# A change to a kernel

A Trainium2 kernel in raw Bass. Each change is traced through the code before it is run; then its result is given, and at the end why.

## The inputs

The reference program's inputs, by name, type and shape:

~~~text
x: float32 [2048, 256]
adj: float32 [2048, 2048]
L0_gnn_weight: float32 [256, 256]
L0_gnn_bias: float32 [256]
L0_gnn_node_w: float32 [256, 1]
L0_gnn_edge_w: float32 [256, 256]
L1_gnn_W_sa: float32 [256, 256]
L1_gnn_a_sa: float32 [1, 512]
L1_gnn_W_gcnb: float32 [256, 256]
L1_gnn_b_gcnb: float32 [256]
L1_gnn_Wa: float32 [1, 512]
L1_gnn_ba: float32 [1]
L1_gnn_Wb: float32 [1, 512]
L1_gnn_bb: float32 [1]
L2_gnn_weight: float32 [256, 256]
L3_gnn_W1: float32 [256, 512]
L3_gnn_b1: float32 [512]
L3_gnn_W2: float32 [512, 512]
L3_gnn_b2: float32 [512]
L3_gnn_W3: float32 [512, 256]
L3_gnn_b3: float32 [256]
~~~

## The kernel

This version passes the check below. Parts that the changes do not touch are left out, as marked.

~~~python
from contextlib import ExitStack
import numpy as np
import concourse.bass as bass
from concourse import mybir
F32 = mybir.dt.float32
F32R = mybir.dt.float32r
BF16 = mybir.dt.bfloat16
F16 = mybir.dt.float16
ALU = mybir.AluOpType
ACT = mybir.ActivationFunctionType
AX_X = mybir.AxisListType.X
RMAX = bass.bass_isa.ReduceOp.max
RADD = bass.bass_isa.ReduceOp.add
HI, LO = 0, 1
class Chain:
    def __init__(self, eng, sem):
        self.eng, self.sem, self.base, self.n = eng, sem, 0, 0
    def link(self, ins):
        ins.then_inc(self.sem, 1)
# ... lines 20 to 29 left out
        eng.wait_ge(sem, value)
def pause(eng, turns):
    eng.sem_inc(turns, 1)
def tile(tensor, t):
    return tensor[:, bass.ds(t, 1), :].rearrange("p a d -> p (a d)")
def build(nc, x_in, adj_in, w0_in, b0_in, node_in, edge_in, wsa_in, asa_in, wg_in, bg_in,
          wa_in, ba_in, wb_in, bb_in, wl2_in, W1_in, b1_in, W2_in, b2_in, W3_in, b3_in, out):
    N, D = x_in.shape
    HID = W1_in.shape[1]
    P = 128
    T = N // P
    KD = D // P
    KH = HID // P
    CB = 512
    B = N // CB
    TB = CB // P
    HALF = N // 2
    BIG = 2.0 ** 53
    FAR = 1.0e38
    EPS = 1e-5
    SLOPE = 0.01
    XS = 2048.0
    TOP = 16384.0
    RE = 6
    DEEP = RE // 2
# ... lines 55 to 61 stand in the diff
    ROW_BANK = (2, 3, 0, 1)
    P0 = [(what, b, f) for what, b in (("turn", 0), ("turn", 1), ("h", 0), ("turn", 2), ("h", 1), ("turn", 3), ("h", 2),
                                       ("h", 3)) for f in range(KD)]
    P0_SUP = len(P0)
    P0_GROUPS = P0_SUP + T
    TURNS, GROUP, KEPT = T // 2, 4 * KD * P, 3
    LATER_LOADED = {9: 4}
    PLACES = 75
    SUMMED = {t: t - 2 if t < TB - 1 else t - 3 for t in range(2, T) if t != TB - 1}
    HIGH_ROUND = {T - 4: range(0, 2), T - 3: range(2, 6), T - 2: range(6, 10)}
    LOW_ROUND = {T - 2: range(0, 4), T - 1: range(4, 9)}
    TURN_BANK = (4, 5, 6, 6, 6, 7, 6, 6)
    AGG_EARLY = 8
    AGG_FIRST = (2, 2, 1, 1, 1, 1)
    assert HID == CB and N == 2 * 8 * P
    def kept_banks(t):
        return range(max(TB, t + 1) // TB, B) if t < T - 1 else ()
    def banks_kept(t, last):
        return sum(len(kept_banks(r)) for r in range(t)) + sum(c <= last for c in kept_banks(t))
    def kept_places():
        until, first_at = [0] * PLACES, {}
        for r in range(T - 1):
            for c in kept_banks(r):
                tiles = range(max(TB * c, r + 1), TB * c + TB)
                at = next(s for s in range(PLACES) if len(until[s:s + len(tiles)]) == len(tiles)
                          and all(last <= r for last in until[s:s + len(tiles)]))
                until[at:at + len(tiles)] = tiles
# ... lines 89 to 99 left out
    with ctx:
# ... lines 101 to 106 left out
        before = ExitStack()
# ... lines 108 to 111 left out
        before = ExitStack()
# ... lines 113 to 118 left out
        before = ExitStack()
# ... lines 120 to 156 left out
        def rows_at(k, last):
            return sum(ROW_AT[t] == k for t in range(TB, last + 1))
        wlf = in_room(0, KD, D)
        W2f = in_room(0, KH, HID)
        W3f = in_room(0, KH, D)
        ob = in_room(KH * D, 2, D)
# ... lines 163 to 195 left out
        agg = pair(lay123, "agg", [P, KD, CB])
        lay1 = ExitStack()
        H = pair(lay1, "H", [P, T, D + 2])
# ... lines 199 to 210 left out
        lay1.close()
        lay23 = ExitStack()
        hf = sb(lay23, "hf", [P, 2, CB])
        hh = pair(lay23, "hh", [P, KH, CB])
        b1c = sb(lay23, "b1c", [P, KH])
        b2c = sb(lay23, "b2c", [P, KH])
        w12 = ExitStack()
        W1s = pair(w12, "W1s", [P, KD, HID])
        W2s = pair(w12, "W2s", [P, KH, HID])
        W1f = sb(w12, "W1f", [P, KD, HID])
        w12.close()
        w3 = ExitStack()
        W3s = pair(w3, "W3s", [P, KH, D])
        F = sb(w3, "F", [P, T, D])
        w3.close()
        sb(lay23, "gap", [P, (3 * KD + 2 * KH) * HID])
        wl2 = ExitStack()
        wls = pair(wl2, "wls", [P, KD, D])
        wl2.close()
        G = sb(lay23, "G", [P, T + AHEAD, HID])
        lay23.close()
        lay123.close()
        ps = ctx.enter_context(nc.psum_tensor("ps", [P, 8, CB], F32))
        def bank(n, cols=CB):
            return ps[:, n, 0:cols]
        def agg_bank(layer, b, f):
            return 4 + f + (2 * (b % 2) if layer else 0)
        def bank16(n):
            return ps[:, n, :].bitcast(F16)
        def turned16(t, part, k):
            q = (t % 2 * 2 + part) * KD + k
            return xT16[:, t // 2 % KEPT, q * P:(q + 1) * P]
        def adj(b, jt):
            return adjT[:, bass.ds(b, 1), jt, :].rearrange("p a c -> p (a c)")
        def g16(t, part, c0=0, cols=HID):
            slot = t if t < STORED else t + AHEAD
            return G[:, slot, :].bitcast(F16)[:, part * HID + c0:part * HID + c0 + cols]
        f16 = x16[:, :, :, :].rearrange("p a t d -> p (a t d)").rearrange("p (t c) -> p t c", t=T)
        x_first, x_landed = sem("x_first"), [sem(f"x_landed{c}") for c in range(B)]
        we_landed, we_ready = sem("we_landed"), sem("we_ready")
        w0_landed, adj_landed = sem("w0_landed"), [sem(f"adj_landed{k}") for k in range(AB)]
        bias1_landed = sem("bias1_landed")
        wt1_landed, wt2_landed = sem("wt1_landed"), sem("wt2_landed")
        wh_landed, w3_landed = sem("wh_landed"), sem("w3_landed")
        const_ready = sem("const_ready")
        w_ready = sem("w_ready")
        wp_hi, wp_ready = sem("wp_hi"), sem("wp_ready")
        p0_mm, p0_hi, p0_lo = sem("p0_mm"), sem("p0_hi"), sem("p0_lo")
        node_max, node_gmax, node_neg = sem("node_max"), sem("node_gmax"), sem("node_neg")
        node_exp, node_sum = sem("node_exp"), sem("node_sum")
        s_kept, row0_placed = sem("s_kept"), sem("row0_placed")
        e_mm, e_read, e_maxed = sem("e_mm"), sem("e_read"), sem("e_maxed")
        adjT_landed = [sem(f"adjT_landed{k}") for k in range(AB)]
        row_landed, row_turned = ([sem(f"{name}{k}") for k in range(2)] for name in ("row_landed", "row_turned"))
# ... lines 265 to 275 left out
        agg_mm, agg_hi, agg_lo = sem("agg_mm"), sem("agg_hi"), sem("agg_lo")
# ... lines 277 to 286 left out
        o2_mm, relu_ready, y2_ready = sem("o2_mm"), sem("relu_ready"), sem("y2_ready")
        h_mm, h_f, h_lo = sem("h_mm"), sem("h_f"), sem("h_lo")
        r_mm, r_copied, r_maxed = sem("r_mm"), sem("r_copied"), sem("r_maxed")
# ... lines 290 to 293 left out
        CREDITS = {"act": ((h_f, 2), (r_copied, 2), (relu_ready, TB)), "dve": ((h_lo, 2), (r_maxed, 2), (y2_ready, 2))}
# ... lines 295 to 297 left out
        def _(sp):
            x_tiles = x_in.rearrange("(t p) d -> p t d", p=P)
            sp.dma_start(x[:, 0:2, :], x_tiles[:, 0:2, :]).then_inc(x_first, 16)
            for c in range(B):
                tiles = slice(TB * c if c else 2, TB * c + TB)
                sp.dma_start(x[:, tiles, :], x_tiles[:, tiles, :]).then_inc(x_landed[c], 16)
# ... lines 304 to 361 left out
        def _(pool):
# ... lines 363 to 411 left out
            def conv_high(t):
                pool.wait_ge(y_normed, t + 1)
                nc.gpsimd.tensor_scalar(x16[:, HI, t, :], x[:, t, :], XS, None, ALU.mult).then_inc(conv_hi, 1)
# ... lines 415 to 463 left out
            own.link(nc.gpsimd.tensor_copy(W3s[HI][:, :, :], W3f[:, :, :]))
            nc.gpsimd.tensor_tensor(W3s[LO][:, :, :], W3f[:, :, :], W3s[HI][:, :, :].bitcast(F32), ALU.subtract) \
# ... lines 466 to 482 left out
        def _(pe):
            mm = nc.tensor.matmul
            def project(to, s, cols, w, width, tiles=None):
                tiles = tiles or range(KD)
                for k in tiles:
                    for a, b in ((HI, HI), (HI, LO), (LO, HI)):
                        ins = mm(to, s[a][:, k, cols], w[b][:, k, 0:width],
                                 start=(k == 0 and (a, b) == (HI, HI)),
                                 stop=(k == tiles[-1] and a == LO))
                return ins
            pe.wait_ge(const_ready, 3)
            def group0(n):
                if n >= 4:
                    pe.wait_ge(p0_lo, n - 3)
                to = 4 + n % 4
                if n < P0_SUP:
                    what, b, f = P0[n]
                    if what == "turn":
                        for k in range(TB):
                            if k % 2 == 0:
                                pe.wait_ge(x_landed[b] if b or k else x_first, 16)
                            ins = nc.tensor.transpose(ps[:, to, k * P:(k + 1) * P],
                                                      x[:, b * TB + k, f * P:(f + 1) * P], ident[:, :])
                    else:
                        pe.wait_ge(we_ready, 1)
                        pe.wait_ge(p0_lo, P0.index(("turn", b, KD - 1)) + 1)
                        for k in range(KD):
                            for p, q in ((HI, HI), (HI, LO), (LO, HI)):
                                ins = mm(bank(to), wes[p][:, k, f * P:(f + 1) * P], xT0[q][:, k, b * CB:(b + 1) * CB],
                                         start=(k == 0 and (p, q) == (HI, HI)), stop=(k == KD - 1 and p == LO))
                else:
                    t = n - P0_SUP
                    pe.wait_ge(w_ready, 1)
                    ins = project(bank(to, D + 2), xT0, slice(t * P, (t + 1) * P), w0s, D + 2)
                ins.then_inc(p0_mm, 1)
            def scores(t):
# ... lines 519 to 522 left out
                for c in range(B):
# ... lines 524 to 527 left out
                    for m in range(TB * c, min(own, TB * c + TB)):
                        ins = nc.tensor.transpose(ps[:, c, (m - TB * c) * P:(m - TB * c + 1) * P],
                                                  kept[:, kept_at(m, t), :], ident[:, :])
                    first, last = max(own, TB * c), TB * c + TB
                    for k in range(KD) if first < last else ():
                        for p, q in ((HI, HI), (HI, LO), (LO, HI)):
                            ins = mm(ps[:, c, (first - TB * c) * P:CB],
                                     hT[p][:, k, t * P:(t + 1) * P], hT[q][:, k, first * P:last * P],
                                     start=(k == 0 and (p, q) == (HI, HI)), stop=(k == KD - 1 and p == LO))
                    ins.then_inc(e_mm, 1)
            def weighted(t):
# ... lines 539 to 542 left out
                for jt in range(T):
                    if t == 0 and jt % TB == 0:
                        pe.wait_ge(sup_lo, jt // TB + 1)
                    for part, c0 in ((HI, 0), (HI, D), (LO, 0)):
                        ins = mm(bank(6 + u, D), PT(part, t)[:, jt, :], sup[:, jt, c0:c0 + D],
                                 start=(jt == 0 and (part, c0) == (HI, 0)), stop=(jt == T - 1 and part == LO))
                ins.then_inc(pv_mm, 1)
# ... lines 550 to 556 left out
            for t in range(2, T):
                scores(t)
                if t == 6:
                    pe.wait_ge(wsmax_ready, 1)
                    nc.tensor.transpose(bank(4, P), gw[:, 0:1].to_broadcast([P, P]), ident[:, :]).then_inc(wsmax_all, 1)
                if t in SUMMED:
                    weighted(SUMMED[t])
            def turn16(g):
                to = TURN_BANK[g]
# ... lines 566 to 572 left out
                if to in TURN_BANK[:g]:
                    pe.wait_ge(t16_read, max(n for n in range(g) if TURN_BANK[n] == to) + 1)
                for i in range(2):
                    for part in (HI, LO):
                        for k in range(KD):
                            q = (2 * i + part) * KD + k
                            ins = nc.tensor.transpose(bank16(to)[:, q * P:(q + 1) * P],
                                                      x16[:, part, 2 * g + i, k * P:(k + 1) * P], identb[:, :])
                ins.then_inc(t16_mm, 1)
            def project16(g):
# ... lines 583 to 590 left out
                for t in (2 * g, 2 * g + 1):
                    for k in range(KD):
                        for p, q in ((HI, HI), (HI, LO), (LO, HI)):
                            ins = mm(bank(t % 4, D + 4), turned16(t, p, k), w16[:, q, k, :],
                                     start=(k == 0 and (p, q) == (HI, HI)), stop=(k == KD - 1 and p == LO))
                ins.then_inc(p1_mm, 1)
            def left_row(b):
# ... lines 598 to 604 left out
                for k in range(TB):
                    ins = nc.tensor.transpose(ps[:, 6 if b == 2 else 7, k * P:(k + 1) * P],
                                              ex[:, b * TB + k, 1:2].to_broadcast([P, P]), ident[:, :])
                ins.then_inc(sl_mm, 1)
            def aggregate_tiles(layer, b, f, jts):
                for jt in jts:
                    if jt == 0:
                        n = layer * B + b
# ... lines 613 to 616 left out
                    if f == 0 and isinstance(b, int) and b == 0:
                        pe.wait_ge(conv_lo, layer * T + jt + 1)
                    for part in (HI, LO):
                        ins = mm(bank(agg_bank(layer, b, f)), x16[:, part, jt, f * P:(f + 1) * P],
                                 adj(b, jt), start=(jt == 0 and part == HI),
                                 stop=(jt == T - 1 and part == LO))
                    if jt == T - 1:
                        ins.then_inc(agg_mm, 1)
            def aggregate(layer, b, f):
                aggregate_tiles(layer, b, f, range(T))
# ... lines 627 to 649 left out
            def attend(b, pair):
                pe.wait_ge(es_lo, b * PAIRS + pair + 1)
                for jt in (2 * pair, 2 * pair + 1):
                    for k in range(TB):
                        if jt == 0 and b:
                            pe.wait_ge(z_ready, (b - 1) * TB + k + 1)
                        for p, q in ((HI, HI), (HI, LO), (LO, HI)):
                            ins = mm(bank(k, D + 2), es[p][:, (b * T + jt) % RE, k * P:(k + 1) * P], H[q][:, jt, :],
                                     start=(jt == 0 and (p, q) == (HI, HI)), stop=(jt == T - 1 and p == LO))
                ins.then_inc(e_used, 1)
            def neighbours(b):
                pe.wait_ge(agg_lo, (b + 1) * KD)
                for k in range(TB):
                    project(bank(G_BANK[k], D + 2), agg, slice(k * P, (k + 1) * P), wgs, D + 2).then_inc(g_mm, 1)
            def block1(b):
                first, tiles = (0, AGG_TILES) if b else (AGG_EARLY, AGG_FIRST)
                wait_from(pe, g_ev, b * TB)
                if b:
                    for k in range(2):
                        pe.wait_ge(row_turned[k], 16 * rows_at(k, b * TB + TB - 1))
                for pair in range(PAIRS):
                    if pair < len(tiles):
                        for jt in range(first, first + tiles[pair]):
                            for f in range(KD):
                                aggregate_tiles(0, b, f, (jt,))
                        first += tiles[pair]
                    if b == 0 and pair == 0:
                        left_row(2)
                        left_row(3)
                        pe.wait_ge(H_ready, 2)
                        pe.wait_ge(p1_lo, T)
                    attend(b, pair)
                    if pair == len(tiles) - 1:
                        if b == 0:
                            pe.wait_ge(sl_read, B)
                        neighbours(b)
# ... lines 686 to 694 stand in the diff
                    project(bank(k, D), agg, slice(k * P, (k + 1) * P), wls, D).then_inc(o2_mm, 1)
            pe.wait_ge(diag_added, TB)
            for jt in range(T):
                for f in range(KD):
                    aggregate_tiles(1, 0, f, (jt,))
# ... lines 700 to 707 stand in the diff
                pe.wait_ge(agg_lo, (2 * B + b + 1) * KD)
                for o in range(KH):
                    pe.wait_ge(h_f, 2 + b * KH + o - 1)
                    for k in range(KD):
                        for p, q in ((HI, HI), (HI, LO), (LO, HI)):
                            ins = mm(bank(o % 2), W1s[p][:, k, o * P:(o + 1) * P], agg[q][:, k, :],
                                     start=(k == 0 and (p, q) == (HI, HI)), stop=(k == KD - 1 and p == LO))
                    ins.then_inc(h_mm, 1)
            def rows(b, ws, width, last=False, uncounted=0, tiles=range(TB)):
                for k in tiles:
                    n = b * TB + k
                    if last and k >= 2:
                        pe.wait_ge(h_f, 2 + (b + 1) * KH)
                    else:
                        pe.wait_ge(r_copied, 2 + n - 1 - uncounted)
                    to = ROW_BANK[k] if last else 2 + k % 2
                    for o in range(KH):
                        if k == 0:
                            pe.wait_ge(h_lo, 2 + b * KH + o + 1)
                        for p, q in ((HI, HI), (HI, LO), (LO, HI)):
                            ins = mm(bank(to, width), hh[p][:, o, k * P:(k + 1) * P], ws[q][:, o, :],
                                     start=(o == 0 and (p, q) == (HI, HI)), stop=(o == KH - 1 and p == LO))
                    ins.then_inc(r_mm, 1)
            pe.wait_ge(diag_gone, TB)
            for jt in range(T):
# ... lines 733 to 735 left out
            for b in range(1, B):
# ... lines 737 to 739 left out
                rows(b - 1, W2s, HID, tiles=range(TB - (b == B - 1)))
                aggregate(2, b, 1)
            rows(B - 2, W2s, HID, tiles=(TB - 1,))
            hidden1(B - 1)
            rows(B - 1, W2s, HID, last=True)
            pe.drain().then_inc(h1_done, 1)
            def hidden2(b, o):
                pe.wait_ge(h_f, 2 + (B + b - 1) * KH + o + 1)
                for jt in range(T):
                    for part in (HI, LO):
                        ins = mm(bank(4 + o), g16(jt, part, o * P, P), adj(b, jt),
                                 start=(jt == 0 and part == HI), stop=(jt == T - 1 and part == LO))
                ins.then_inc(h_mm, 1)
            for i, jt in enumerate(ORDER):
                pe.wait_ge(c3_lo, i + 1)
                for o in range(KH):
                    for part in (HI, LO):
                        ins = mm(bank(4 + o), g16(jt, part, o * P, P), adj(0, jt),
                                 start=(i == 0 and part == HI), stop=(i == T - 1 and part == LO))
                    if i == T - 1:
                        ins.then_inc(h_mm, 1)
            pe.wait_ge(wp_ready, 3)
            with pe.Fori(1, B) as b:
                hidden2(b, 0)
# ... lines 764 to 770 stand in the diff
                for k in range(TB):
                    for part in (HI, LO):
                        ins = mm(bank(4 + k, D), adjT[:, 0, jt, k * P:(k + 1) * P], f16[:, jt, part * D:part * D + D],
                                 start=(i == 0 and part == HI), stop=(i == T - 1 and part == LO))
                    if i == T - 1:
                        ins.then_inc(o3_mm, 1)
            def out3(b, k):
                if not isinstance(b, int):
                    pe.wait_ge(o3_read, TB * b + k - TB + 1)
                for jt in range(T):
                    for part in (HI, LO):
                        ins = mm(bank(k, D), adjT[:, bass.ds(b, 1), jt, k * P:(k + 1) * P].rearrange("p a c -> p (a c)"),
                                 f16[:, jt, part * D:part * D + D], start=(jt == 0 and part == HI),
                                 stop=(jt == T - 1 and part == LO))
                ins.then_inc(o3_mm, 1)
            for k in range(TB):
                out3(1, k)
            with pe.Fori(2, B) as b:
                for k in range(TB):
                    out3(b, k)
        @block.scalar
        def _(act):
            own = Chain(act, act_own)
            for s, n in CREDITS["act"]:
                act.sem_inc(s, n)
            run = nc.scalar.activation
            def group0(n):
                act.wait_ge(p0_mm, n + 1)
                if n < P0_SUP:
                    what, b, f = P0[n]
                    to = (xT0 if what == "turn" else hT)[HI][:, f, b * CB:(b + 1) * CB]
                    run(to, bank(4 + n % 4), ACT.Copy).then_inc(p0_hi, 1)
                else:
                    run(supf[:, n - P0_SUP, :], bank(4 + n % 4, D), ACT.Copy).then_inc(p0_hi, 1)
            def make_fill(t):
# ... lines 806 to 808 left out
                run(fill[:, t % 2, :], adjb[:, t % AB, :], ACT.Copy, scale=BIG, bias=-BIG,
                    accum_out=deg[:, t:t + 1]).then_inc(fill_ready, 1)
            def keep_row(t):
                for c in kept_banks(t):
# ... lines 813 to 815 left out
                    to = kept[:, at:at + TB * c + TB - first, :].rearrange("p a b -> p (a b)")
                    run(to if t else em[:, 1, c * CB:c * CB + CB], ps[:, c, (first - TB * c) * P:CB], ACT.Copy) \
                        .then_inc(s_kept, 1)
            def place_row0():
                act.wait_ge(s_kept, banks_kept(1, -1))
                act.wait_ge(p0_mm, P0_GROUPS)
                run(kept[:, 0:T - TB, :].rearrange("p a b -> p (a b)"), em[:, 1, CB:N], ACT.Copy).then_inc(row0_placed, 1)
            def exp_row(t):
                act.wait_ge(e_maxed, t + 1)
                run(em[:, t % 2, :], em[:, t % 2, :], ACT.Exp, bias=negm[:, t:t + 1], accum_out=Z[:, t:t + 1]) \
                    .then_inc(exp_done, 1)
            def p_high(t):
                wait_from(act, PT_landed[HI], 16 * t)
                act.wait_ge(exp_done, t + 1)
                for h in range(2):
                    cols = slice(h * HALF, (h + 1) * HALF)
                    if t:
                        act.wait_ge(p_lo, 2 * t - 1 + h)
                    run(ph[:, cols], em[:, t % 2, cols], ACT.Copy, scale=TOP).then_inc(p_hi, 1)
# ... lines 835 to 850 left out
            run(nl[:, :], nl[:, :], ACT.Exp, bias=nst[:, 2:3], accum_out=nst[:, 3:4]).then_inc(node_exp, 1)
            act.wait_ge(scale_ready, 1)
            for c in range(TB):
                part0 = slice(c * T // TB, (c + 1) * T // TB)
                run(sup[:, part0, 0:D], supf[:, part0, :], ACT.Copy, scale=g1[:, 2:3]).then_inc(sup_hi, 1)
            def conv_high(tiles):
                for t in tiles:
# ... lines 858 to 860 left out
                    run(x16[:, HI, t, :], x[:, t, :], ACT.Copy, scale=XS).then_inc(conv_hi, 1)
# ... lines 862 to 868 left out
                if t + 1 < T:
                    make_fill(t + 1)
                if t + 1 == TB - 1:
                    keep_row(t + 1)
                exp_row(t)
                p_high(t)
                conv_high(HIGH_ROUND.get(t, ()))
            conv_high(range(10, 13))
            def turned_read(g):
                act.wait_ge(t16_mm, g + 1)
                act.wait_ge(e_read, 2 * T)
                if g >= KEPT:
                    act.wait_ge(p1_mm, g - KEPT + 1)
                run(xT16[:, g % KEPT, :], bank16(TURN_BANK[g]), ACT.Copy).then_inc(t16_read, 1)
            def projected(g):
                act.wait_ge(p1_mm, g + 1)
                two, at = slice(2 * g, 2 * g + 2), 2 * (g % 2)
                own.link(run(vj[:, two, :], ps[:, at:at + 2, D:D + 1], ACT.Exp, scale=gw[:, 4:5]))
                for i in range(2):
                    t = 2 * g + i
                    run(H[HI][:, t, 0:D], bank(at + i, D), ACT.Copy, scale=vj[:, t, :]).then_inc(p1_hi, 1)
            def column(first, last):
                run(H[HI][:, first:last, D:D + 1], vj[:, first:last, :], ACT.Copy).then_inc(H_ready, 1)
            def left_row(b):
                act.wait_ge(sl_mm, b + 1)
                run(slrow[:, b * CB:(b + 1) * CB], bank(6 if b == 2 else 7), ACT.Copy).then_inc(sl_read, 1)
            def agg_high(layer, b, f):
                act.wait_ge(agg_mm, (layer * B + b) * KD + f + 1)
                run(agg[HI][:, f, :], bank(agg_bank(layer, b, f)), ACT.Copy, scale=1.0 / XS).then_inc(agg_hi, 1)
            def edge_exp(b, pair):
                n, s = b * PAIRS + pair, slice(2 * (b * PAIRS + pair) % RE, 2 * (b * PAIRS + pair) % RE + 2)
                act.wait_ge(tm_ready, 2 * (n + 1))
                wait_from(act, e_used, n + 1 - DEEP)
                own.link(run(es[HI][:, s, :], tm[:, s, :], ACT.Exp, scale=SLOPE - 1.0))
                run(tm[:, s, :], tm[:, s, :], ACT.Exp, scale=SLOPE - 1.0).then_inc(ef_ready, 1)
            def gates(b):
                act.wait_ge(g_ev, (b + 1) * TB)
                run(gate[:, :, :], gate[:, :, :], ACT.Tanh, scale=0.5).then_inc(gate_tanh, 1)
            def gated(b):
                act.wait_ge(gate_ready, b + 1)
                for k in range(TB):
                    run(g4[:, k, :], g4[:, k, :], ACT.Copy, scale=gate[:, k, 1:2]).then_inc(gated_ready, 1)
            def sigmoid(b, k):
                m = b * TB + k
                act.wait_ge(z_ready, m + 1)
                own.link(run(z[:, k, :], z[:, k, :], ACT.Tanh, scale=0.5))
                act.wait_ge(y_normed, T + m - 1)
                run(y[:, k % 2, :], z[:, k, :], ACT.Copy, scale=0.5, bias=0.5).then_inc(sig_ready, 1)
            def conv_high(layer, t, scale):
                act.wait_ge(y_normed, layer * T + t + 1)
                run(x16[:, HI, t, :], x[:, t, :], ACT.Copy, scale=scale).then_inc(conv_hi, 1)
            def block1(b):
                for pair in range(DEEP, PAIRS):
                    if b and pair - DEEP < TB:
                        sigmoid(b - 1, pair - DEEP)
                    edge_exp(b, pair)
                    if pair == 6:
# ... lines 926 to 949 left out
            left_row(1)
            edge_exp(0, 1)
            left_row(2)
            left_row(3)
            act.wait_ge(ex_ready, 1)
            run(wi[:, :], ex[:, :, 1], ACT.Exp, scale=SLOPE).then_inc(w_exp, 1)
            edge_exp(0, 2)
            for b in range(B):
                block1(b)
            for t in range(2 * TB, T - TB):
                conv_high(1, t, dsc[:, t:t + 1])
            sigmoid(B - 1, 0)
            sigmoid(B - 1, 1)
            sigmoid(B - 1, 2)
            conv_high(1, T - 4, dsc[:, T - 4:T - 3])
            sigmoid(B - 1, 3)
            for t in range(T - 3, T):
                conv_high(1, t, dsc[:, t:t + 1])
            act.drain().then_inc(l1_done, 1)
            def relu2(b, tiles=range(TB)):
                for k in tiles:
                    n = b * TB + k
                    act.wait_ge(o2_mm, n + 1)
                    act.wait_ge(y2_ready, 2 + n - 1)
                    run(xb[:, k % 2, :], bank(k, D), ACT.Relu, scale=dinv[:, bass.ds(n, 1)]).then_inc(relu_ready, 1)
# ... lines 975 to 983 stand in the diff
                for t in range(3 * k, 3 * k + 3):
                    conv_high(2, t, XS)
            for t in range(T - TB, T):
                conv_high(2, t, XS)
            act.wait_ge(wh_landed, 80)
            for f, s in ((W1f[:, :, :], W1s), (W2f, W2s)):
                run(s[HI][:, :, :], f, ACT.Copy).then_inc(wp_hi, 1)
            act.drain().then_inc(l2_done, 1)
            act.wait_ge(l2_done, 4)
            act.wait_ge(wh_landed, 80)
            def hidden(b, o, frm, bias, scale):
                n = b * KH + o
                act.wait_ge(h_mm, n + 1)
                run(hh[HI][:, o, :], bank(frm), ACT.Relu, bias=bias[:, o:o + 1], scale=scale)
                act.wait_ge(r_maxed, 2 + n - 1)
                run(hf[:, o % 2, :], bank(frm), ACT.Relu, bias=bias[:, o:o + 1], scale=scale).then_inc(h_f, 1)
            def rows(b, to, first, width, tiles=range(TB)):
                for k in tiles:
                    act.wait_ge(r_mm, b * TB + k + 1)
                    run(tile(to, b * TB + k + first), bank(2 + k % 2, width), ACT.Copy).then_inc(r_copied, 1)
            def mid(b):
                for o in range(KH):
                    hidden(b, o, o % 2, b1c, 1.0)
                rows(b, G, AHEAD, HID, range(TB - (b == B - 2)))
            agg_high(2, 0, 0)
# ... lines 1009 to 1013 left out
            rows(B - 2, G, AHEAD, HID, (TB - 1,))
            for o in range(KH):
                hidden(B - 1, o, o % 2, b1c, 1.0)
            act.wait_ge(scale_ready, 2)
            for jt in ORDER:
                if jt >= STORED:
                    act.wait_ge(r_mm, jt + 1)
                    frm = bank(ROW_BANK[jt - STORED], HID)
# ... lines 1022 to 1025 left out
                run(g16(jt, HI), frm, ACT.Copy, scale=g1[:, 2:3]).then_inc(c3_hi, 1)
            act.drain().then_inc(h1_done, 1)
            act.wait_ge(h1_done, 4)
            for o in range(KH):
                hidden(B, o, 4 + o, b2c, g1[:, 3:4])
            with act.Fori(1, B) as b:
                rows(B + b - 1, F, -B * TB, D)
                for o in range(KH):
                    hidden(B + b, o, 4 + o, b2c, g1[:, 3:4])
            act.wait_ge(scale_ready, 3)
            for jt in ORDER:
                if jt >= STORED:
                    act.wait_ge(r_mm, T + jt + 1)
                    frm = bank(ROW_BANK[jt - STORED], D)
                else:
                    frm = F[:, jt, :]
                run(f16[:, jt, 0:D], frm, ACT.Copy, scale=g1[:, 2:3]).then_inc(c3_hi, 1)
            act.drain().then_inc(h2_done, 1)
        @block.vector
        def _(dve):
# ... lines 1046 to 1048 left out
            tt, stt, ts = nc.vector.tensor_tensor, nc.vector.scalar_tensor_tensor, nc.vector.tensor_scalar
# ... lines 1050 to 1052 left out
            def low(to, frm, high):
                return tt(to, frm, high.bitcast(F32), ALU.subtract)
            def normed(m, u, to):
                dve.wait_ge(rstd_ready, m + 1)
                ts(to, y[:, u, :], mv[:, u, 0:1], rstd[:, u, 1:2], ALU.subtract, ALU.mult).then_inc(y_normed, 1)
# ... lines 1058 to 1066 left out
            for n, (what, b, f) in enumerate(P0):
# ... lines 1068 to 1073 left out
                parts, cols = (xT0 if what == "turn" else hT), slice(b * CB, (b + 1) * CB)
                low(parts[LO][:, f, cols], bank(4 + n % 4), parts[HI][:, f, cols]).then_inc(p0_lo, 1)
# ... lines 1076 to 1079 left out
            def masked_max(t, u, h):
# ... lines 1081 to 1084 left out
                cols = slice(h * HALF, (h + 1) * HALF)
                nc.vector.tensor_tensor_reduce(out=em[:, u, cols], in0=banks, in1=fill[:, t % 2, cols], scale=1.0,
                                               scalar=-3.0e38, op0=ALU.add, op1=ALU.max,
                                               accum_out=mx[:, u, h:h + 1]).then_inc(e_read, 1)
            def p_low(t, u):
                wait_from(dve, PT_landed[LO], 16 * t)
                for h in range(2):
                    dve.wait_ge(p_hi, 2 * t + h + 1)
                    cols = slice(h * HALF, (h + 1) * HALF)
                    stt(pl[:, cols], em[:, u, cols], TOP, ph[:, cols], ALU.mult, ALU.subtract).then_inc(p_lo, 1)
            def final0(t, u):
# ... lines 1096 to 1101 left out
                stt(y[:, u, :], bank(6 + u, D), rowf[:, u, 2:3], xb[:, u, :], ALU.mult, ALU.add).then_inc(pv_read, 1)
# ... lines 1103 to 1112 left out
            def weight_products():
                dve.wait_ge(wt1_landed, 7 * 16)
                for k in range(KD):
                    for g, c in ((0, D), (1, 0)):
                        own.link(nc.vector.tensor_tensor_reduce(
                            out=scr, in0=wsx[:, k, 0:D], in1=arow[:, c:c + D], scale=1.0, scalar=0.0,
# ... lines 1119 to 1121 left out
            def weight_parts():
                dve.wait_ge(wsmax_all, 1)
                own.link(nc.vector.reduce_max(gw[:, 1:2], bank(4, P), AX_X))
                own.link(ts(gw[:, 3:4], gw[:, 1:2], 1e-30, 1.0 / TOP, ALU.max, ALU.mult))
                own.link(nc.vector.reciprocal(gw[:, 2:3], gw[:, 3:4]))
                own.link(ts(gw[:, 3:4], gw[:, 3:4], 1.0 / XS, None, ALU.mult))
                own.link(ts(gw[:, 4:5], gw[:, 3:4], -SLOPE, None, ALU.mult))
                own.link(ts(w16[:, HI, :, :], wsx, gw[:, 2:3], None, ALU.mult))
                stt(w16[:, LO, :, :], wsx, gw[:, 2:3], w16[:, HI, :, :], ALU.mult, ALU.subtract) \
                    .then_inc(w16_ready, 1)
            def conv_first(tiles):
                for t in tiles:
# ... lines 1134 to 1136 left out
                    stt(x16[:, LO, t, :], x[:, t, :], XS, x16[:, HI, t, :], ALU.mult, ALU.subtract) \
                        .then_inc(conv_lo, 1)
            def projected(g):
                two, at = slice(2 * g, 2 * g + 2), 2 * (g % 2)
                dve.wait_ge(p1_hi, 2 * g + 2)
                ts(ex[:, two, :], ps[:, at:at + 2, D:D + 4], gw[:, 3:4], None, ALU.mult).then_inc(ex_made, 1)
                for i in range(2):
                    t = 2 * g + i
                    stt(H[LO][:, t, 0:D], bank(at + i, D), vj[:, t, :], H[HI][:, t, 0:D].bitcast(F32),
# ... lines 1146 to 1156 left out
            for t in range(T):
# ... lines 1158 to 1160 left out
                nc.vector.tensor_reduce(smax[:, t:t + 1], bank(4 + n % 4, D), AX_X, ALU.max,
# ... lines 1162 to 1170 left out
            for c in range(TB):
                part0 = slice(c * T // TB, (c + 1) * T // TB)
                dve.wait_ge(sup_hi, c + 1)
                stt(sup[:, part0, D:2 * D], supf[:, part0, :], g1[:, 2:3], sup[:, part0, 0:D], ALU.mult, ALU.subtract) \
# ... lines 1175 to 1189 left out
            conv_first(range(12, 13))
            normed(T - 3, 1, x[:, T - 3, :])
            for part in (HI, LO):
                own.link(nc.vector.memset(H[part][:, :, D + 1:D + 2].bitcast(F32), 0.0))
            final0(T - 2, 0)
            conv_first(range(13, 14))
            projected(0)
            normed(T - 2, 0, x[:, T - 2, :])
            conv_first(range(T - 2, T - 1))
            final0(T - 1, 1)
            projected(1)
            normed(T - 1, 1, x[:, T - 1, :])
            projected(2)
            conv_first(range(T - 1, T))
            for g in range(3, 6):
                projected(g)
            def gate_parts():
                split(wgx, wgs)
                dve.sem_inc(w_ready, 1)
                dve.wait_ge(bias1_landed, 48)
                own.link(tt(ex[:, :, 2:4], ex[:, :, 2:4], bab[:, :, :].to_broadcast([P, T, 2]), ALU.add))
                dve.sem_inc(ex_ready, 1)
                dve.wait_ge(dinv_ready, 1)
                ts(dsc[:, :], dinv[:, :], XS, None, ALU.mult).then_inc(dsc_ready, 1)
                dve.wait_ge(w_exp, 1)
                own.link(ts(wi[:, :], wi[:, :], EPS, None, ALU.mult))
            def agg_low(layer, b, f):
                dve.wait_ge(agg_hi, (layer * B + b) * KD + f + 1)
                stt(agg[LO][:, f, :], bank(agg_bank(layer, b, f)), 1.0 / XS, agg[HI][:, f, :].bitcast(F32),
                    ALU.mult, ALU.subtract).then_inc(agg_lo, 1)
            def edge_scores(b, pair):
                j0 = 2 * pair
                if b and pair == 0:
                    for k in range(2):
                        dve.wait_ge(row_turned[k], 16 * rows_at(k, b * TB + TB - 1))
                own.link(ts(nb[:, :, :], adjT[:, bass.ds(b, 1), j0:j0 + 2, :].rearrange("p a j c -> p (a j) c"), -1.0, -FAR, ALU.add, ALU.mult))
                wait_from(dve, es_lo, b * PAIRS + pair + 1 - DEEP)
                for jt in (j0, j0 + 1):
                    stt(tm[:, (b * T + jt) % RE, :], slrow[:, b * CB:(b + 1) * CB], ex[:, jt, 0:1], nb[:, jt % 2, :],
                        ALU.add, ALU.max).then_inc(tm_ready, 1)
                dve.wait_ge(tm_ready, 2 * (b * PAIRS + pair + 1))
            def edge_low(b, pair):
                n, s = b * PAIRS + pair, slice(2 * (b * PAIRS + pair) % RE, 2 * (b * PAIRS + pair) % RE + 2)
                dve.wait_ge(ef_ready, n + 1)
                wait_from(dve, e_used, n + 1 - DEEP)
                low(es[LO][:, s, :], tm[:, s, :], es[HI][:, s, :]).then_inc(es_lo, 1)
            def neighbours(b):
                for k in range(TB):
                    n = b * TB + k
                    dve.wait_ge(g_mm, n + 1)
                    wait_from(dve, sig_ready, n + 1 - TB)
                    own.link(tt(g4[:, k, :], bank(G_BANK[k], D), brow[:, :], ALU.add))
                    tt(gate[:, k, :], ps[:, G_BANK[k], D:D + 2], tile(ex, n)[:, 2:4], ALU.add).then_inc(g_ev, 1)
            def make_gates(b):
                dve.wait_ge(gate_tanh, b + 1)
                ts(gate[:, :, :], gate[:, :, :], 0.5, 0.5, ALU.mult, ALU.add).then_inc(gate_ready, 1)
            def joined(b):
# ... lines 1247 to 1251 left out
                own.link(stt(rz[:, :], rz[:, :], gw[:, 3:4], gate[:, :, 0], ALU.mult, ALU.mult))
                for k in range(TB):
                    n = b * TB + k
                    dve.wait_ge(gated_ready, n + 1)
                    stt(z[:, k, :], bank(k, D), rz[:, k:k + 1], g4[:, k, :], ALU.mult, ALU.add) \
# ... lines 1257 to 1267 left out
            def block1(b):
                last = b == B - 1
# ... lines 1270 to 1279 left out
                if not last:
                    edge_scores(b + 1, 0)
                make_gates(b)
                if last:
# ... lines 1284 to 1288 left out
                if not last:
# ... lines 1290 to 1292 left out
            def conv_low(layer, t, scale):
                dve.wait_ge(conv_hi, layer * T + t + 1)
                stt(x16[:, LO, t, :], x[:, t, :], scale, x16[:, HI, t, :], ALU.mult, ALU.subtract) \
# ... lines 1296 to 1299 left out
            dve.wait_ge(sl_read, 1)
            edge_scores(0, 0)
            projected(TURNS - 2)
            edge_scores(0, 1)
            projected(TURNS - 1)
            dve.wait_ge(H_ready, 1)
            low(H[LO][:, :, D:D + 1], vj[:, :, :], H[HI][:, :, D:D + 1]).then_inc(H_ready, 1)
            dve.wait_ge(ex_made, TURNS)
            edge_low(0, 0)
            edge_low(0, 1)
            edge_scores(0, 2)
            gate_parts()
            dve.wait_ge(sl_read, B)
            for b in range(B):
                block1(b)
            for t in range(2 * TB, T - TB):
                conv_low(1, t, dsc[:, t:t + 1])
            for k in range(TB - 1):
                residual(B - 1, k)
            conv_low(1, T - TB, dsc[:, T - TB:T - TB + 1])
            residual(B - 1, TB - 1)
            for t in range(T - TB + 1, T):
                conv_low(1, t, dsc[:, t:t + 1])
            dve.drain().then_inc(l1_done, 1)
            dve.wait_ge(l1_done, 4)
# ... lines 1325 to 1332 stand in the diff
                        normed(2 * T + n - 2, k % 2, tile(x, n - 2))
                    y_free(2 * T + n)
                    tt(y[:, k % 2, :], xb[:, k % 2, :], tile(x, n), ALU.add).then_inc(y2_ready, 1)
# ... lines 1336 to 1349 stand in the diff
            for n, (f, s) in enumerate(((W1f[:, :, :], W1s), (W2f, W2s))):
                dve.wait_ge(wp_hi, n + 1)
                low(s[LO][:, :, :], f, s[HI][:, :, :]).then_inc(wp_ready, 1)
            dve.drain().then_inc(l2_done, 1)
            dve.wait_ge(l2_done, 4)
            def weight_bound(i, w):
                nc.vector.tensor_reduce(wm[:, i, 0:1], w.rearrange("p a b -> p (a b)"), AX_X, ALU.max,
                                        apply_absolute_value=True).then_inc(wmax_ready, 1)
            def hidden_low(b, first=0):
                for o in range(KH):
                    n = b * KH + o
                    dve.wait_ge(h_f, 2 + n + 1)
                    low(hh[LO][:, o, :], hf[:, o % 2, :], hh[HI][:, o, :]).then_inc(h_lo, 1)
                    nc.vector.reduce_max(gm[:, bass.ds(n - first, 1)], hf[:, o % 2, :], AX_X).then_inc(r_maxed, 1)
            def bound_scale(n):
                dve.wait_ge(wmax_all, n - 1)
                own.link(ts(wm[:, n - 2, 1:2], wm[:, n - 2, 1:2], HID / TOP, None, ALU.mult))
                dve.wait_ge(r_maxed, 2 + (n - 1) * T)
                nc.vector.reduce_max(g1[:, 0:1], gm[:, :], AX_X).then_inc(tmax_ready, 1)
                dve.wait_ge(gmax_ready, n)
                own.link(ts(g1[:, 3:4], g1[:, 1:2], wm[:, n - 2, 1:2], 1e-30, ALU.mult, ALU.max))
                nc.vector.reciprocal(g1[:, 2:3], g1[:, 3:4]).then_inc(scale_ready, 1)
            agg_low(2, 0, 0)
            weight_bound(0, W2f)
            for b in range(1, B):
# ... lines 1375 to 1380 left out
            for i, jt in enumerate(ORDER):
                dve.wait_ge(c3_hi, i + 1)
                frm = bank(ROW_BANK[jt - STORED], HID) if jt >= STORED else G[:, jt + AHEAD, :]
                stt(g16(jt, LO), frm, g1[:, 2:3], g16(jt, HI), ALU.mult, ALU.subtract).then_inc(c3_lo, 1)
# ... lines 1385 to 1391 left out
            for i, jt in enumerate(ORDER):
                dve.wait_ge(c3_hi, T + i + 1)
                frm = bank(ROW_BANK[jt - STORED], D) if jt >= STORED else F[:, jt, :]
                stt(f16[:, jt, D:2 * D], frm, g1[:, 2:3], f16[:, jt, 0:D], ALU.mult, ALU.subtract).then_inc(c3_lo, 1)
            dve.drain().then_inc(h2_done, 1)
            def final3(t, u):
# ... lines 1398 to 1401 left out
                stt(y[:, u, :], bank(at, D), g1[:, 3:4], xb[:, u, :], ALU.mult, ALU.add).then_inc(o3_read, 1)
# ... lines 1403 to 1434 left out
~~~

## The check

Each version is built for the chip and then run in the instruction-level simulator with its race detector on. The run must end, and the outputs must be finite and agree with the reference within bounds. A version can fail by a data race, a semaphore race, a deadlock, NaN or inf, wrong values, a read of memory that it has not written, or a refusal by the build. The simulator fills memory that was never written with NaN and refuses most reads of bytes that still belong to an earlier tile.

## Change 1, to the kernel above

~~~diff
--- before.py
+++ after.py
@@ -55,7 +55,7 @@
     AB = 4
     PAIRS = T // 2
     G_BANK = (6, 7, 4, 5)
-    AGG_TILES = (4, 3, 3, 2, 2, 2)
+    AGG_TILES = (4, 4, 2, 2, 2, 2)
     AHEAD = 3
     STORED = T - TB
     ORDER = [t for k in range(TB) for t in (STORED + k, 3 * k, 3 * k + 1, 3 * k + 2)]
@@ -686,9 +686,9 @@
             for b in range(B):
                 block1(b)
             pe.drain().then_inc(l1_done, 1)
-            def out2(b):
+            def out2(b, tiles=range(TB)):
                 pe.wait_ge(w_ready, 3)
-                for k in range(TB):
+                for k in tiles:
                     if k == 0:
                         pe.wait_ge(agg_lo, (B + b + 1) * KD)
                     pe.wait_ge(relu_ready, TB + (b - 1) * TB + k + 1)
@@ -700,8 +700,9 @@
             for b in range(1, B):
                 pe.wait_ge(diag_added, TB * (b + 1))
                 aggregate(1, b, 0)
-                out2(b - 1)
+                out2(b - 1, range(TB if b < B - 1 else 2))
                 aggregate(1, b, 1)
+            out2(B - 2, range(2, TB))
             out2(B - 1)
             pe.drain().then_inc(l2_done, 1)
             def hidden1(b):
@@ -764,7 +765,16 @@
                 rows(B + b - 1, W3s, D, uncounted=TB)
                 for o in range(1, KH):
                     hidden2(b, o)
-            rows(2 * B - 1, W3s, D, last=True, uncounted=TB)
+            for o in range(KH):
+                pe.wait_ge(h_lo, 2 + (2 * B - 1) * KH + o + 1)
+                for k in range(TB):
+                    if o == 0 and k < 2:
+                        pe.wait_ge(r_copied, 2 + (2 * B - 1) * TB + k - 1 - TB)
+                    for p, q in ((HI, HI), (HI, LO), (LO, HI)):
+                        ins = mm(bank(ROW_BANK[k], D), hh[p][:, o, k * P:(k + 1) * P], W3s[q][:, o, :],
+                                 start=(o == 0 and (p, q) == (HI, HI)), stop=(o == KH - 1 and p == LO))
+                    if o == KH - 1:
+                        ins.then_inc(r_mm, 1)
             pe.drain().then_inc(h2_done, 1)
             for i, jt in enumerate(ORDER):
                 pe.wait_ge(c3_lo, T + i + 1)
@@ -975,9 +985,10 @@
             agg_high(1, 0, 0)
             for b in range(1, B):
                 agg_high(1, b - 1, 1)
-                relu2(b - 1)
+                relu2(b - 1, range(TB if b < B - 1 else 2))
                 agg_high(1, b, 0)
             agg_high(1, B - 1, 1)
+            relu2(B - 2, range(2, TB))
             act.wait_ge(agg_mm, 2 * B * KD)
             for k in range(TB):
                 relu2(B - 1, (k,))
@@ -1325,8 +1336,8 @@
             dve.wait_ge(wt2_landed, 16)
             own.link(nc.vector.tensor_copy(wls[HI][:, :, :], wlf[:, :, :]))
             low(wls[LO][:, :, :], wlf[:, :, :], wls[HI][:, :, :]).then_inc(w_ready, 1)
-            def block2(b, between=lambda k: None):
-                for k in range(TB):
+            def block2(b, between=lambda k: None, tiles=range(TB)):
+                for k in tiles:
                     n = b * TB + k
                     dve.wait_ge(relu_ready, TB + n + 1)
                     if k >= 2:
@@ -1336,14 +1347,15 @@
                     dve.wait_ge(y2_ready, 2 + n + 1)
                     moments(k % 2)
                     between(k)
-                for k in (TB - 2, TB - 1):
+                for k in (TB - 2, TB - 1) if TB - 1 in tiles else ():
                     normed(2 * T + b * TB + k, k % 2, tile(x, b * TB + k))
             agg_low(1, 0, 0)
             for b in range(1, B):
                 agg_low(1, b - 1, 1)
-                block2(b - 1)
+                block2(b - 1, tiles=range(TB if b < B - 1 else 2))
                 agg_low(1, b, 0)
             agg_low(1, B - 1, 1)
+            block2(B - 2, tiles=range(2, TB))
             block2(B - 1, lambda k: [conv_low(2, t, XS) for t in range(3 * k, 3 * k + 3)])
             for t in range(T - TB, T):
                 conv_low(2, t, XS)
~~~

### Trace

1. Hunks, in order.
 - `AGG_TILES`: (4,3,3,2,2,2) becomes (4,4,2,2,2,2). It indexes `aggregate_tiles(0, b, f, ...)` in PE `block1` for b>0.
 - PE `out2` gets `tiles`. It touches `agg`, `wls`, banks 0..3, `relu_ready`, `agg_lo`, `o2_mm`.
 - PE layer 2 loop: at b = B-1 only two tiles of `out2(b - 1)` run before `aggregate(1, b, 1)`; the other two run after it.
 - PE last `rows` becomes an o-outer loop. It touches `hh`, `W3s`, banks 2,3,0,1, `h_lo`, `r_copied`, `r_mm`.
 - ACT: `relu2(b - 1, ...)` is split the same way, with the tail after `agg_high(1, B - 1, 1)`.
 - DVE: `block2` gets `tiles`, its closing `normed` pair becomes conditional, and the loop is split likewise.

2. Constants. The assert gives N = 2048, HID = CB = 512, so T = 16, B = 4, TB = 4, KH = 4, PAIRS = 8. `agg_bank` returns 4+f+2*(b%2) within 8 banks, and four `agg` groups fill banks 4..7, so KD = 2 and D = 256.

3. `AGG_TILES`. Does it still cover every jt once? 4+4+2+2+2+2 = 16, so `first` runs 0,4,8,10,12,14,16. The length stays 6, so `if pair == len(tiles) - 1` still places `neighbours(b)` at pair 5. jt = 0 still falls in pair 0, where the bank waits of `aggregate_tiles` sit. One later tile per f moves from pair 2 to pair 1; for b>0 its only conditional wait, `conv_lo`, is not taken. The order within each bank is still jt ascending. This closes on the sum and the unchanged length. Any use of the tuple in left-out lines is not visible.

4. The new last `rows` on PE, b = 2B-1 = 7. Waits: `h_lo` >= 2 + 28 + o + 1 = 31+o, the same value the old `k == 0` branch formed. `r_copied` for k = 0,1: 2 + 28 + k - 1 - 4 = 25, 26. Supply: the credit of 2, 12 copies in layer 2 (three blocks of four), and 12 in the `act.Fori(1, B)` loop, giving 26. The value 25 means the copy of b=6, k=2 out of bank 2 is done, and 26 means that of k=3 out of bank 3. The banks match `ROW_BANK[0..1]` = 2, 3.

5. Are banks 0 and 1 free for k = 2,3 now that the `h_f` wait is gone? Their earlier contents were the last layer-2 rows, read by ACT and DVE at the jt = 14 and 15 steps of the `c3` loops. PE waited `c3_lo` up to i+1 = 16 in the `ORDER` loop before `hidden2`. DVE's `c3_lo` follows `c3_hi`, so both readers are past. `hidden2` writes banks 4+o only. So the dropped wait protected nothing here.

6. Four groups are now open at once, each starting on o == 0 with its own `start`. Could one clear another's bits? The Trainium skill's PSUM page says `first_mm` clears the whole 2 KiB bank over the written quadrants, and only that bank. The groups lie in banks 2, 3, 0, 1, so they are independent. `r_mm` is incremented at o = 3 in k order 0..3, as ACT's `r_mm >= T + jt + 1` expects. Could PE stall ACT? ACT's `hidden(7, o, ...)` waits `h_mm` and `r_maxed`, neither of which follows from `r_mm`. No cycle.

7. Layer 2 split, semaphore counts. At b = 3, `out2(2, range(2))` waits `agg_lo >= (4+2+1)*2 = 14` at k = 0, and `relu_ready >= 4+4+k+1` = 9, 10. The tail has k = 2,3: `relu_ready >= 11, 12`, which with 4 credits means relu tiles 6 and 7 of block 1. Those are done early. ACT's tail `relu2` for n = 10, 11 waits `o2_mm >= 11, 12` and `y2_ready >= 11, 12`. DVE's `block2(2, range(2))` raises `y2_ready` to 2+10 = 12. Counts are reachable, and each engine keeps the tile order 8..15. No deadlock appears.

8. DVE split. For tiles 0,1, `TB - 1 in tiles` is false, so the closing pair is skipped. The tail's k = 2,3 takes the `if k >= 2` branch and normalises n-2 = 8, 9, then the closing pair gives 10, 11. All four tiles of block 2 are normalised once, in order.

9. The data under the split: who overwrites `agg`? It is `agg = pair(lay123, "agg", [P, KD, CB])`: one slot per f for each part, with no block index. `agg_high(layer, b, f)` writes `agg[HI][:, f, :]` whole, and `agg_low` writes `agg[LO][:, f, :]` whole. `out2` reads `agg` columns k*P..(k+1)*P for both f through `project(bank(k, D), agg, ...)`.

10. Old protection, b = 3. ACT ran `relu2(2)`, whose last wait is `o2_mm >= 12`, before `agg_high(1, 3, 0)`. The increment rides on the last matmul of `project`, and the Trainium skill's PSUM page says engine-attached updates fire on completion. So every PE read of block 2's `agg` was finished before ACT wrote block 3's over it. `agg_high(1, 3, 0)` itself waits only `agg_mm >= 15`, which says nothing about those reads.

11. New order on ACT, b = 3: `agg_high(1, 2, 1)`; `relu2(2, range(2))`, waiting `o2_mm` up to 10; `agg_high(1, 3, 0)`, waiting `agg_mm >= (4+3)*2+0+1 = 15`; `agg_high(1, 3, 1)`, waiting `agg_mm >= 16`; then `relu2(2, (2, 3))`.
 New order on PE: `aggregate(1, 3, 0)` raises `agg_mm` to 15; `out2(2, range(2))` raises `o2_mm` to 10; `aggregate(1, 3, 1)` raises `agg_mm` to 16; then `out2(2, (2, 3))` reads `agg[..][:, 0..1, 256:512]`.

12. Is anything left that makes ACT's write wait for the tail reads? For `agg_high(1, 3, 0)` ACT needs `agg_mm` 15 and `o2_mm` 10, both given before the tail is issued. For `agg_high(1, 3, 1)` it needs 16, given just before the tail. Nothing waits for `o2_mm` 12. Conversely, does PE's tail wait for the write? It has `w_ready` and `relu_ready` 11, 12 (step 7); the `agg_lo` wait is under `k == 0` and is skipped. The jt == 0 waits of `aggregate_tiles` are partly left out; even if they ordered PE after the f = 0 write, `agg_high(1, 3, 1)` stays unordered, because it can fire only after `aggregate(1, 3, 1)` ends and no wait lies between that and the tail reads that could cover it.

13. Same on DVE: `agg_low(1, 3, 0)` waits `agg_hi` 15 and follows `block2(2, range(2))`, whose `relu_ready` waits reach 4+9+1 = 14, so only tiles 8 and 9. It too overwrites `agg[LO]` without waiting for the tail reads.

14. Consequence. PE reads and ACT/DVE writes meet on the same SBUF bytes with no semaphore between. Since 32 matmuls of `aggregate(1, 3, 1)` stand between the head and the tail on PE, ACT's f = 0 write very likely lands first. Tiles 10 and 11 of layer 2 would then be computed from block 3's aggregates, giving wrong values too. The conflict is unordered on any schedule, so the race detector meets it before any output comparison.

15. Weighing. The `AGG_TILES` change and the o-outer rows close; counts and bank use are sound. The split of `out2(B - 2)` removes the `o2_mm >= 12` wait that guarded the single-buffered `agg` before `agg_high(1, 3, ...)`. The expected failure is a data race on `agg` between PE's tail and ACT (then DVE); wrong values come second.

Verdict before the run: it fails with a data race (chance of passing: 3 in 100).

### Result

The version failed with a data race.

~~~text
RaceCondition: Single-core race (core 0)
READ(agg_hi) without proper synchronization with prior op WRITE(agg_hi) which is Activation instruction #343, but this READ is only synchronized with Activation instructions through #340.
Prior Instruction I-6717 : ACT Activation wait:S[agg_mm]>=15 out=[dt.float32r@agg_hi_set:[[1024, 128], [1, 512]]] in=[dt.float32@ps_set+3072:[[4096, 128], [1, 512]], 0, 0.00048828125, 0] func=ActivationFunctionType.Copy  update:S[agg_hi]++1
Current Instruction I-3954 :  PE Matmult wait:S[relu_ready]>=11 out=[dt.float32@ps_set+1024:[[4096, 128], [1, 256]]] in=[dt.float32r@wls_hi_set:[[512, 128], [1, 256]], dt.float32r@agg_hi_set+256:[[1024, 128], [1, 128]]] start_tensor_calc=True stop_tensor_calc=False tile_size=(128, 128) tile_position=(0, 0) 
~~~

## Trying a fix

Steps 9 to 13 found it. The message's READ is PE's I-3954, tile 2 (`agg_hi_set+256`, `relu_ready` 11); the prior WRITE is I-6717, `agg_high(1, 3, 0)`, waiting only for `agg_mm` 15. ACT must wait for `o2_mm` 12 first; DVE inherits that through `agg_hi`.

~~~diff
--- before.py
+++ after.py
@@ -987,4 +987,5 @@
                 agg_high(1, b - 1, 1)
                 relu2(b - 1, range(TB if b < B - 1 else 2))
+                act.wait_ge(o2_mm, TB * b)
                 agg_high(1, b, 0)
             agg_high(1, B - 1, 1)
~~~

At b = 3 the wait is for 12, so both tail tiles have read `agg` before either part is overwritten. PE's tail needs only `relu_ready` 11 and 12, already given, so no cycle shows; for smaller b the wait repeats one passed. The risk is a left-out wait at jt == 0 of `aggregate(1, 3, 1)` that needs block 3's first `agg_lo`, which is unlikely, or a fault in the other hunks that the race hid. Chance of passing: 88 in 100.

The patched version passed the check.

The run confirms the cure: with `act.wait_ge(o2_mm, TB * b)` nothing overwrites `agg` before the tail reads, DVE being covered through `agg_hi`. It gives up overlap of `agg_high(1, 3, 0)` with `aggregate(1, 3, 1)`. The forecast's "needs only" omits `pe.wait_ge(w_ready, 3)`, already passed; its doubt over a jt == 0 wait concerned left-out lines, and no deadlock came. The other hunks were not tested alone, and the patched version was not run on a chip.

## Why change 1 failed

The deciding rule is the one in the message: a read needs synchronization with the earlier write of its bytes. `agg` has no block index, so the next block's write must be ordered after its last reader, directly or through other waits. Before the change that was `o2_mm >= 12`, passed inside `relu2(2)`, which ACT ran whole before `agg_high(1, 3, 0)`.

A chip could give wrong values (not run): the Trainium skill's overview page calls unsynced concurrent access a real hazard, and the tail could project block 3's data.

The trace in hindsight. The verdict before the run was right. Steps 10 to 12 decided it: the lost `o2_mm >= 12`, the write released by `agg_mm >= 15`, and the tail's waits of `relu_ready` 11 and 12.

One detail of step 10 is false: the last wait of `relu2(2)` is `y2_ready >= 12`, which the code places after `o2_mm >= 12`. The step's conclusion stands, because ACT still had to pass `o2_mm >= 12` before `agg_high(1, 3, 0)`.

Step 12 rested partly on the left-out lines of `aggregate_tiles`. The message settles that doubt for f = 0, since PE was ordered only through #340. Step 14's "very likely lands first" was a guess; the message lists the write as the prior operation, which agrees with it for the simulator's order only.

The DVE overwrite of `agg[LO]` in step 13 is not named by the message. The patched version orders it too, because `agg_low(1, 3, 0)` waits for `agg_hi` 15, which ACT raises only after its new wait.

To carry over. When part of a consumer's tiles is deferred past the next block, find which wait kept the next block's write off the shared single buffer, and check that it still covers the last deferred read. Here a readback wait, `o2_mm`, did that silently for `agg`.
